# A change to a kernel

A Trainium2 kernel in raw Bass. Each change is traced through the code before it is run; then its result is given, and at the end why.

## The inputs

The reference program's inputs, by name, type and shape:

~~~text
x: float32 [1, 1024, 128]
ctx_1024: float32 [1, 6404, 128]
mask_1x1xSxS2_ik1: int32 [1, 1, 1024, 6404]
L0_attn_W_in: float32 [128, 4096]
L0_attn_b_in: float32 [4096]
L0_attn_W_out: float32 [1024, 128]
L0_attn_b_out: float32 [128]
L0_ffn_router_W: float32 [128, 8]
L0_ffn_router_b: float32 [8]
L0_ffn_W1: float32 [8, 128, 512]
L0_ffn_b1: float32 [8, 512]
L0_ffn_W2: float32 [8, 512, 128]
L0_ffn_b2: float32 [8, 128]
L1_attn_Wq: float32 [128, 1024]
L1_attn_Wk: float32 [128, 512]
L1_attn_Wv: float32 [128, 512]
L1_attn_Wo: float32 [1024, 128]
L1_xattn_Wv: float32 [8, 8]
L1_xattn_Wk: float32 [8, 8]
L1_xattn_Wq: float32 [8, 8]
L1_xattn_Wo: float32 [128, 128]
L1_xattn_bo: float32 [128]
L1_ffn_ln1_w: float32 [128]
L1_ffn_ln1_b: float32 [128]
L1_ffn_w_qkv: float32 [128, 384]
L1_ffn_w_proj: float32 [128, 128]
L1_ffn_ln2_w: float32 [128]
L1_ffn_ln2_b: float32 [128]
L1_ffn_gate_w: float32 [128, 8]
L1_ffn_gate_b: float32 [8]
L1_ffn_w1: float32 [8, 128, 512]
L1_ffn_w2: float32 [8, 512, 128]
~~~

## The kernel

This version passes the check below. Parts that the changes do not touch are left out, as marked.

~~~python
from contextlib import ExitStack, nullcontext
import numpy as np
import concourse.bass as bass
from concourse import mybir
from concourse.alu_op_type import AluOpType as ALU
F32 = mybir.dt.float32
BF16 = mybir.dt.bfloat16
I32 = mybir.dt.int32
ACT = mybir.ActivationFunctionType
AX = mybir.AxisListType
P = 128
T = 1024
HALF = 512
NT = T // P
KEYS = 6404
NC = -(-KEYS // P)
KPAD = NC * P
HEADS = 16
GROUPS = HEADS // 4
PAIRS = HEADS // 2
D0 = 64
D1 = 32
D8 = 8
# ... lines 24 to 30 left out
BOUND_LIMIT = 30.0
class Names:
    def __init__(self, nc, ctx, stage):
        self.nc, self.ctx, self.stage, self.sems = nc, ctx, stage, []
        ctx.callback(self.clear)
    def sem(self, name):
        self.sems.append(self.nc.alloc_semaphore(f"{self.stage}_{name}"))
        return self.sems[-1]
    def sb(self, name, shape, dt=F32):
        return self.ctx.enter_context(self.nc.sbuf_tensor(f"{self.stage}_{name}", shape, dt))
# ... lines 41 to 44 left out
                def _(pool):
                    self.nc.clear_and_free_semaphores(self.sems)
class Count:
    def __init__(self, eng, sem, base=0):
        self.eng, self.sem, self.base, self.n = eng, sem, base, 0
    def up(self, ins):
        ins.then_inc(self.sem, 1)
        self.n += 1
    def done(self):
        self.eng.wait_ge(self.sem, self.base + self.n)
def half(ap, h):
    return ap[:, h * HALF:(h + 1) * HALF]
# ... lines 57 to 66 left out
        Q = n.sb("Q", [P, 2, T])
        K = n.sb("K", [P, 2, T])
        sq = n.sb("sq", [P, 2, T])
        V = n.sb("V", [P, 2, NT, P])
# ... lines 71 to 75 left out
        rec = n.sb("rec", [P, T])
        wost = n.sb("wost", [P, 2, P])
        H = n.sb("H", [P, T])
        norms = n.sb("norms", [P, 34])
        rows = n.sb("rows", [P, 2])
        s_const, s_set = n.sem("const"), n.sem("set")
        s_w = [n.sem("w0"), n.sem("w1")]
# ... lines 83 to 85 left out
        s_dve = n.sem("dve")
# ... lines 87 to 90 left out
        s_pv = n.sem("pv")
# ... lines 92 to 314 left out
def layer_norm(nc, PS, name, onesd, resid, to, Y=None, bias=None, keep=None, also=None, scale=None, shift=None):
# ... lines 316 to 322 left out
        early = n.sb("early", [P, 1])
        s_set, s_z, s_mean, s_d, s_sq, s_var, s_ln, s_r, s_m, s_out = (
            n.sem(k) for k in ("set", "z", "mean", "d", "sq", "var", "ln", "r", "m", "out"))
# ... lines 326 to 355 left out
            def _(pe):
                for h in range(2):
                    if Y is not None:
                        pe.wait_ge(s_z, h + 1)
                    pe.matmul(PS[:, MEAN[h], :], onesd[:, :], half(src, h), start=True, stop=True).then_inc(s_mean, 1)
                for h in range(2):
                    pe.wait_ge(s_sq, h + 1)
                    pe.matmul(PS[:, VAR[h], :], onesd[:, :], half(sq, h), start=True, stop=True).then_inc(s_var, 1)
# ... lines 364 to 376 left out
def context_mlp(nc, PS, x, w, Y, cross):
    RING = 3
    STEPS = NC // RING
    W3 = RING * P
    assert NC % RING == 0 and STEPS == 2 * NT + 1 and Y == 6
    V, kmax, bad = cross["V"], cross["kmax"], cross["bad"]
# ... lines 383 to 386 left out
        W = n.sb("W", [P, 2 * P])
# ... lines 388 to 396 left out
        s_mask, s_looked, s_dve = n.sem("mask"), n.sem("looked"), n.sem("dve")
        s_w, s_c = n.sem("w"), [n.sem("c0"), n.sem("c1")]
# ... lines 399 to 403 left out
        s_rest = n.sem("rest")
        s_st = [n.sem("st0"), n.sem("st1")]
# ... lines 406 to 410 left out
        def flat(t):
            return t.rearrange("q a b -> q (a b)")
        with nc.Block() as block:
            @block.sync
            def _(sp):
                def load(i, b):
                    sp.wait_ge(s_out, 3 * i if not isinstance(i, int) or i else 1)
                    sp.dma_start(C[:, b, :, :], w["ctx"][bass.ds(RING * i, RING)].rearrange("c p f -> p c f")
                                 ).then_inc(s_c[b], 16)
                sp.dma_start(W[:, :], w["cross_w"][:, 0:2 * P]).then_inc(s_w, 16)
                steps(sp, load)
# ... lines 422 to 543 left out
def routed_mlp(nc, PS, name, x, ident, w, func, weighted):
    Y = (4, 6)
    with ExitStack() as ctx:
        n = Names(nc, ctx, name)
        W = n.sb("W", [P, 2, 2 * FF])
# ... lines 549 to 558 left out
        E = n.sb("E", [P, NT, EXPERTS])
        top = n.sb("top", [P, NT, 1])
        G = n.sb("G", [P, NT, EXPERTS])
        GT = n.sb("GT", [EXPERTS, T])
        s_small, s_w = n.sem("small"), [n.sem("w0"), n.sem("w1")]
        s_logits, s_dve, s_e, s_gates, s_gt, s_gtc = (n.sem(k) for k in ("logits", "dve", "e", "gates", "gt", "gtc"))
        s_h, s_a, s_y, s_comb = (n.sem(k) for k in ("h", "a", "y", "comb"))
        def flat(t):
            return t.rearrange("q a b -> q (a b)")
        with nc.Block() as block:
            @block.sync
            def _(sp):
                sp.dma_start(small[:, 0:320], w["small"]).then_inc(s_small, 16)
                for e in range(2):
                    sp.dma_start(W[:, e, :], w["experts"][e]).then_inc(s_w[e], 16)
                with sp.Fori(1, EXPERTS // 2) as i:
                    for k in range(2):
                        sp.wait_ge(s_y, (2 * i + k - 1) * FC + 2)
                        sp.dma_start(W[:, k, :], w["experts"][bass.ds(2 * i + k, 1)].rearrange("a p f -> (a p) f")
                                     ).then_inc(s_w[k], 16)
# ... lines 579 to 647 left out
            def _(dve):
# ... lines 649 to 667 left out
                gates = dve.tensor_tensor(G[:, :, :], L[:, :, :], top[:, :, :].to_broadcast(all8), ALU.is_equal)
                if weighted:
# ... lines 670 to 676 left out
                    gates = dve.tensor_tensor(G[:, :, :], G[:, :, :], top[:, :, :].to_broadcast(all8), ALU.mult)
# ... lines 678 to 693 left out
NARROW_BLOCKS = [[(i, j) for j in range(3) for i in range(3)]]
WIDE_BLOCKS = [[(0, 0), (0, 1), (1, 0)], [(1, 1), (0, 2), (2, 0)]]
def when(eng, flag, value):
    return nullcontext() if flag is None else eng.If(eng.value_load(flag[0:1, 0:1], min_val=0, max_val=1) == value)
def attention(nc, PS, name, w, wide, cus, scale, maxes, V, out, ident, identb, flag=None, early=None):
    d = D1 if wide else D8
    blocks = WIDE_BLOCKS if wide else NARROW_BLOCKS
    tiles = len(blocks)
    B = len(blocks[0]) * d
    EDGE = B // 32 * 32
# ... lines 704 to 709 left out
    NB = 3 if maxes else 2
    RING = 2 if maxes else 3
    UNROLL = 6
    with ExitStack() as ctx:
# ... lines 714 to 719 left out
        E = n.sb("E", [P, 2, 4, T])
        vst = n.sb("vst", [P, 2, per, 4, 32])
        ones = n.sb("ones", [P, 32])
        O = n.sb("O", [P, 1 if maxes else GROUPS, T])
# ... lines 724 to 728 left out
        s_set = [n.sem(f"set{b}") for b in range(NB)]
        s_vst = n.sem("vst")
# ... lines 731 to 733 left out
        s_s = n.sem("s")
        s_e = n.sem("e")
        s_pv = n.sem("pv")
        s_v = n.sem("v")
# ... lines 738 to 743 left out
        s_to = n.sem("to")
        s_ot = n.sem("ot")
        s_dve = n.sem("dve")
        def flat(t):
            return t.rearrange("q a b -> q (a b)")
# ... lines 749 to 770 left out
        with nc.Block() as block:
            @block.gpsimd
            def _(pool):
              with when(pool, flag, 1):
                if early is None:
                    for b in range(1, NB):
                        zero(pool, b)
# ... lines 778 to 935 left out
            def _(dve):
              with when(dve, flag, 1):
# ... lines 938 to 997 left out
                for sg in range(GROUPS * per):
# ... lines 999 to 1021 left out
                    else:
                        if g and maxes:
                            dve.wait_ge(s_to, 2 * g)
                        dve.wait_ge(s_pv, (sg + 1) * cus + 2)
                        dve.tensor_copy(O[:, 0 if maxes else g, :], flat(PS[:, 6:8, :])).then_inc(s_acc, 1)
                    if not wide and maxes:
                        divide(g)
                if wide:
                    for piece in range(8):
                        quotient(GROUPS * per - 1, piece)
# ... lines 1032 to 1043 stand in the diff
                    for t in range(NT):
                        last = pe.transpose(PS[:, 2 + t // 4, (t % 4) * P:(t % 4 + 1) * P], H[:, t, :], ident[:, :])
                    last.then_inc(s_t, 1)
                    pe.wait_ge(s_c, 1)
                for h in range(2):
                    for g in range(groups):
                        of = half(HT, h) if ident is not None else H[:, g, h * HALF:(h + 1) * HALF]
# ... lines 1051 to 1053 left out
            def _(dve):
                if ident is not None:
                    dve.wait_ge(s_t, 1)
                    dve.tensor_copy(HT[:, :], PS[:, 2:4, :].rearrange("q a b -> q (a b)")).then_inc(s_c, 1)
# ... lines 1058 to 1062 left out
        W = n.sb("W", [P, 2, 2 * P])
# ... lines 1064 to 1067 left out
        S = n.sb("S", [P, 2, T])
        R = n.sb("R", [P, 2, 2, T])
        parts = n.sb("parts", [P, 2, 3, T], BF16)
        s_w, s_v = [n.sem("w0"), n.sem("w1")], n.sem("v")
        s_eo, s_ta = n.sem("eo"), n.sem("ta")
        s_vals, s_prod, s_wo = n.sem("vals"), n.sem("prod"), n.sem("wo")
        s_left = [n.sem(f"left{r}") for r in range(3)]
        s_part = [n.sem(f"part{r}") for r in range(3)]
        s_st = [n.sem("st0"), n.sem("st1")]
        def flat(t):
            return t.rearrange("q a b -> q (a b)")
        with nc.Block() as block:
            @block.sync
            def _(sp):
                sp.dma_start(wv[:, :], w["wv"]).then_inc(s_v, 16)
                sp.dma_start(wo2[:, :, :], w["wo2"]).then_inc(s_v, 16)
                for o in range(OPS):
                    b = o % 2
                    if o >= 2:
                        sp.wait_ge(s_ta, 2 * (o - 1))
                    sp.dma_start(W[:, b, :], w["weq"][o]).then_inc(s_w[b], 16)
                    sp.dma_start(C[:, b, :, :], w["tables"][o]).then_inc(s_w[b], 16)
# ... lines 1090 to 1164 left out
def plain_operands(nc, PS, name, x, weights, q, k, V, wproj):
    with ExitStack() as ctx:
        n = Names(nc, ctx, name)
        R = n.sb("R", [P, 2, 3, T])
        parts = n.sb("parts", [P, 2, 3, T], BF16)
        W = n.sb("W", [P, 3 * P])
        s_w, s_qk, s_act, s_rest, s_v, s_vals, s_st = (n.sem(t) for t in ("w", "qk", "act", "rest", "v", "vals", "st"))
        with nc.Block() as block:
            @block.sync
            def _(sp):
                sp.dma_start(W[:, :], weights[:, 0:3 * P]).then_inc(s_w, 16)
                sp.dma_start(wproj[:, :], weights[:, 3 * P:4 * P]).then_inc(s_w, 16)
                for o, to in enumerate((q, k)):
                    sp.wait_ge(s_act, 3 * o + 3)
                    sp.dma_start(to.rearrange("r f t -> f r t"), parts[:, o, :, :]).then_inc(s_st, 16)
                sp.wait_ge(s_st, 32)
            @block.tensor
            def _(pe):
                pe.wait_ge(s_w, 32)
                for o in range(2):
                    for h in range(2):
                        last = pe.matmul(PS[:, 2 * o + h, :], W[:, o * P:(o + 1) * P], half(x, h), start=True, stop=True)
                    last.then_inc(s_qk, 1)
                for c in range(NT):
                    last = pe.matmul(PS[:, 4 + c // 4, (c % 4) * P:(c % 4 + 1) * P], x[:, c * P:(c + 1) * P],
                                     W[:, 2 * P:3 * P], start=True, stop=True, skip_group_check=True)
                last.then_inc(s_v, 1)
            @block.scalar
            def _(act):
                for o in range(2):
                    for r in range(3):
                        if r == 0:
                            act.wait_ge(s_rest, 3 * o + 1)
                        else:
                            act.wait_ge(s_rest, 3 * o + 1 + r)
                        act.activation(parts[:, o, r, :], R[:, o, r, :], ACT.Copy).then_inc(s_act, 1)
            @block.vector
            def _(dve):
                for o in range(2):
                    dve.wait_ge(s_qk, o + 1)
                    dve.tensor_copy(R[:, o, 0, :], PS[:, 2 * o:2 * o + 2, :].rearrange("q a b -> q (a b)")).then_inc(s_rest, 1)
                    for r in range(1, 3):
                        dve.wait_ge(s_act, 3 * o + r)
                        dve.wait_ge(s_rest, 3 * o + r)
                        dve.tensor_tensor(R[:, o, r, :], R[:, o, r - 1, :], parts[:, o, r - 1, :], ALU.subtract
                                          ).then_inc(s_rest, 1)
# ... lines 1211 to 1346 stand in the diff
        s_set, s_ld, s_mask = n.sem("set"), n.sem("ld"), n.sem("mask")
        s_bias = n.sem("bias")
        s_s, s_add = n.sem("s"), n.sem("add")
        s_top, s_sub = n.sem("top"), n.sem("sub")
        s_e, s_t, s_tc = n.sem("e"), n.sem("t"), n.sem("tc")
# ... lines 1352 to 1357 stand in the diff
                body(2 * i + 1, 1)
                body(2 * i + 2, 0)
        def tiles(eng, body, before=None):
# ... lines 1361 to 1365 left out
        loads = 16 * 2 * len(NARROW_BLOCKS[0])
        with nc.Block() as block:
            @block.sync
# ... lines 1369 to 1374 stand in the diff
                        for to, of, part in ((Q, w["q"], i), (K, w["k"], j)):
                            sp.dma_start(to[r * D8:(r + 1) * D8, :, :],
                                         of[part, bass.ds(g * 32, 32), :].rearrange("(j i) t -> i j t", i=D8)
                                         ).then_inc(s_ld, 16)
                def masks(g, t):
                    sp.wait_ge(s_bias, g * NT + t + 1)
                    sp.dma_start(mask[:, :], w["mask"][bass.ds(t * P, P), :]).then_inc(s_mask, 16)
                tiles(sp, masks, load)
            @block.tensor
            def _(pe):
              with when(pe, flag, 0):
                pe.sem_inc(s_pv, 2)
                pe.sem_inc(s_t, 2)
                def tile(g, t):
                    pe.wait_ge(s_ld, g * loads + loads)
                    for j in range(4):
                        u = (g * NT + t) * 4 + j
                        pe.wait_ge(s_add, u * STEPS + 2)
                        def scores(i, b):
                            pe.wait_ge(s_add, u * STEPS + i + 1)
                            pe.matmul(PS[:, b, 0:W3], Q[:, j, bass.ds(t * P, P)], K[:, j, bass.ds(i * W3, W3)],
                                      start=True, stop=True).then_inc(s_s, 1)
                        steps(pe, scores)
                        pe.wait_ge(s_o, u + 1)
                        def weigh(i, b):
# ... lines 1400 to 1406 left out
                            for c in range(3):
                                of = ET[:, b, c * P:(c + 1) * P]
                                pe.matmul(PS[:, 6, 0:D8], of, V[:, bass.ds(3 * i + c, 1), bass.ds(g * 32 + j * D8, D8)
                                                                ].rearrange("q a b -> q (a b)"),
                                          start=first and c == 0, stop=False, skip_group_check=True)
                                last = pe.matmul(PS[:, 7, 0:D8], of, ones[:, :], start=first and c == 0, stop=False,
                                                 skip_group_check=True)
# ... lines 1414 to 1419 stand in the diff
                act.sem_inc(s_e, 2)
                def tile(g, t):
                    for j in range(4):
                        u = (g * NT + t) * 4 + j
                        act.wait_ge(s_sub, u + 1)
                        act.wait_ge(s_t, u * STEPS + 2)
                        def exponentials(i, b):
                            act.wait_ge(s_t, u * STEPS + i + 1)
                            act.activation(E[:, b, :], S[:, bass.ds(i * W3, W3)], ACT.Exp, scale=CROSS_SCALE).then_inc(s_e, 1)
                        steps(act, exponentials)
                tiles(act, tile)
            @block.vector
            def _(dve):
              with when(dve, flag, 0):
                dve.sem_inc(s_add, 2)
                dve.sem_inc(s_tc, 2)
                dve.sem_inc(s_o, 1)
                dve.sem_inc(s_bias, 1)
                dve.memset(Q.rearrange("q a b -> q (a b)"), 0.0).then_inc(s_set, 1)
                dve.memset(K.rearrange("q a b -> q (a b)"), 0.0).then_inc(s_set, 1)
# ... lines 1440 to 1445 stand in the diff
                    dve.wait_ge(s_bias, g * NT + t + 2)
                    for j in range(4):
                        u = (g * NT + t) * 4 + j
                        dve.wait_ge(s_e, u * STEPS + 2)
                        def add(i, b):
                            at = bass.ds(i * W3, W3)
                            dve.wait_ge(s_s, u * STEPS + i + 1)
                            dve.tensor_tensor(S[:, at], PS[:, b, 0:W3], bias[:, at], ALU.add).then_inc(s_add, 1)
# ... lines 1454 to 1459 left out
                        def copy(i, b):
                            dve.wait_ge(s_t, u * STEPS + i + 3)
                            dve.wait_ge(s_pv, u * STEPS + i + 1)
                            dve.tensor_copy(ET[:, b, :], PS[:, 2 + b, 0:W3]).then_inc(s_tc, 1)
                        steps(dve, copy)
                        dve.wait_ge(s_pv, u * STEPS + STEPS + 2)
                        dve.reciprocal(rec[:, :], PS[:, 7, 0:1]).then_inc(s_rec, 1)
                        dve.wait_ge(s_rec, u + 1)
                        dve.tensor_scalar(out[:, bass.ds(t, 1), bass.ds(g * 32 + j * D8, D8)].rearrange("q a b -> q (a b)"),
# ... lines 1469 to 1492 stand in the diff
        normed = n.sb("normed", [P, T])
        xa = n.sb("xa", [P, T])
        xxa = n.sb("xxa", [P, T])
        layer_norm(nc, PS, "lastn1", onesd, x, normed, scale=cols[:, 2:3], shift=cols[:, 3:4])
        with ExitStack() as inner:
            m = Names(nc, inner, "lastat")
            V = m.sb("V", [P, NT, P])
            H = m.sb("H", [P, NT, P])
            wproj = m.sb("wproj", [P, P])
            w = {"q": nc.dram_tensor("last_q", (3, P, T), BF16).ap(), "k": nc.dram_tensor("last_k", (3, P, T), BF16).ap(),
                 "mrow": nc.dram_tensor("last_m", (GROUPS, 3 * 4 * NT, P), BF16).ap(),
# ... lines 1504 to 1510 left out
def decoder(nc, a, out):
    with ExitStack() as ctx:
        n = Names(nc, ctx, "all")
        PS = ctx.enter_context(nc.psum_tensor("banks", [P, 8, HALF], F32))
        x = n.sb("x", [P, T])
        onesd = n.sb("onesd", [P, P])
        ident = n.sb("ident", [P, P])
        identb = n.sb("identb", [P, P], BF16)
        cols = n.sb("cols", [P, 8])
# ... lines 1520 to 1522 left out
            def _(sp):
                sp.dma_start(x[:, :], a["xT"]).then_inc(s_in, 16)
                sp.dma_start(ident[:, :], a["ident"]).then_inc(s_in, 16)
                sp.dma_start(identb[:, :], a["identb"]).then_inc(s_in, 16)
                sp.dma_start(cols[:, :], a["cols"]).then_inc(s_in, 16)
                sp.wait_ge(s_in, 64)
            @block.vector
            def _(dve):
                dve.memset(onesd[:, :], 1.0 / P).then_inc(s_mem, 1)
                dve.wait_ge(s_mem, 1)
        distance_attention(nc, PS, x, a, 6)
        layer_norm(nc, PS, "ln1", onesd, x, x, Y=6, bias=cols[:, 0:1])
        cross = {"V": n.sb("crossV", [P, NC, P]), "kmax": n.sb("crosskmax", [P, NC // 3 + 1]), "bad": n.sb("bad", [P, 4]),
                 "k": nc.dram_tensor("cross_k", (3, P, KPAD), BF16).ap(),
                 "kaux": nc.dram_tensor("cross_kaux", (4, KPAD), BF16).ap()}
        context_mlp(nc, PS, x, a, 6, cross)
# ... lines 1539 to 1548 stand in the diff
            def _(sp):
                sp.dma_start(out, x[:, :]).then_inc(s_out, 16)
                sp.wait_ge(s_out, 16)
# ... lines 1552 to 1558 left out
    return np.concatenate([c.transpose(0, 2, 1), c], axis=2)
def _experts(w1, w2):
    w2 = w2.reshape(EXPERTS, FC, P, P).transpose(0, 2, 1, 3).reshape(EXPERTS, P, FF)
    return np.concatenate([w1, w2], axis=2)
# ... lines 1563 to 1575 left out
def _rotary(wq, wk, wv, wo):
# ... lines 1577 to 1584 left out
    tables = np.stack(tables).astype(np.float32).reshape(2, 2, GROUPS, P, T).transpose(0, 2, 3, 1, 4)
    wo = wo.reshape(GROUPS, P, 2, P).transpose(1, 2, 0, 3).reshape(P, 2, HALF)
    return {"rot_w": weights, "rot_tables": tables.reshape(2 * GROUPS, P, 2, T), "rot_wv": wv, "rot_wo": wo}
# ... lines 1588 to 1599 stand in the diff
            "kaux": np.repeat(np.array([[0], [1], [1], [1]]), KPAD, axis=1).astype(bf16),
            "identb": np.eye(P).astype(bf16)}
def _layout(inputs):
    f = {k: np.asarray(v) for k, v in inputs.items()}
    W = f["L0_attn_W_in"].reshape(P, PAIRS, 2, 4, D0)
# ... lines 1605 to 1610 left out
    rows = np.zeros((P, 2), np.float32)
    rows[64, 0] = rows[97, 1] = 1.0
# ... lines 1613 to 1646 left out
~~~

## The check

Each version is built for the chip and then run in the instruction-level simulator with its race detector on. The run must end, and the outputs must be finite and agree with the reference within bounds. A version can fail by a data race, a semaphore race, a deadlock, NaN or inf, wrong values, a read of memory that it has not written, or a refusal by the build. The simulator fills memory that was never written with NaN and refuses most reads of bytes that still belong to an earlier tile. The race detector takes semaphore waits and drains, with what follows from them, as order. Queue order serves between TensorE's matmuls and transposes, except in the row-tile case below; on another engine it does not order a compute instruction's write after an earlier compute instruction's read, whatever the distance. It also counts as data races, when nothing orders them, two engines on one PSUM bank and 32-partition quadrant, reads included; two matmuls from different row tiles of one tiling mode into one bank and quadrant; and two Pool instructions in which different Q7 cores both read or both write the same 16 partitions, the cores being counted from each operand's start partition. A wait on an engine's compute instruction covers its earlier compute instructions. Most reads of SBUF or PSUM bytes last written under another tensor's name are refused, padding included.

## Change 1, to the kernel above

~~~diff
--- before.py
+++ after.py
@@ -1032,12 +1032,16 @@
                 if not wide and not maxes:
                     for g in range(GROUPS):
                         divide(g)
-def project(nc, PS, name, weight, H, groups, ident=None):
+def project(nc, PS, name, weight, H, groups, ident=None, early=None):
     with ExitStack() as ctx:
         n = Names(nc, ctx, name)
         HT = n.sb("HT", [P, T])
         s_t, s_c, s_p = n.sem("t"), n.sem("c"), n.sem("p")
         with nc.Block() as block:
+            if early is not None:
+                @block.sync
+                def _(sp):
+                    early(sp)
             @block.tensor
             def _(pe):
                 if ident is not None:
@@ -1211,136 +1215,318 @@
                 dve.wait_ge(s_v, 1)
                 dve.tensor_copy(V[:, :, :], PS[:, 4:6, :].rearrange("q a (b c) -> q (a b) c", c=P)).then_inc(s_vals, 1)
                 dve.wait_ge(s_vals, 1)
-def rotary_attention(nc, PS, x, a, ident, identb):
+def rotary_attention(nc, PS, x, a, wo, H, ident, identb):
     with ExitStack() as ctx:
         n = Names(nc, ctx, "rot")
         V = n.sb("V", [P, NT, HALF])
-        wo = n.sb("wo", [P, HALF])
-        H = n.sb("H", [P, GROUPS, T])
         w = {"q": nc.dram_tensor("rot_q", (3, HALF, T), BF16).ap(), "k": nc.dram_tensor("rot_k", (3, HALF, T), BF16).ap(),
              "mrow": nc.dram_tensor("rot_m", (GROUPS, 3 * 4 * NT, P), BF16).ap(),
              "weq": a["rot_w"], "tables": a["rot_tables"], "wv": a["rot_wv"], "wo2": a["rot_wo"],
              "qaux": a["qaux"], "kaux": a["kaux"][:, 0:T]}
         rotary_operands(nc, PS, "rotop", x, w, V, wo)
         attention(nc, PS, "rotat", w, True, NT // 2, 0.5, True, V, H, ident, identb)
-        project(nc, PS, "rotpr", wo, H, GROUPS)
 CROSS_SCALE = 1.0 / float(np.sqrt(np.float32(P)))
-def cross_operands(nc, PS, name, x, w, cross, wo, Q, K, flag):
+CROSS_BLOCKS = [(0, 0), (0, 1), (1, 0), (1, 1), (0, 2), (2, 0)]
+CROSS_ROWS = len(CROSS_BLOCKS) * D8
+ROWS = CROSS_ROWS + 4
+class CrossTiles:
+    def __init__(self, nc, ctx, a, cross):
+        n = Names(nc, ctx, "crpre")
+        self.a, self.cross = a, cross
+        self.K = n.sb("K", [P, 4, KPAD], BF16)
+        self.wq = n.sb("wq", [P, P])
+        self.wq8 = n.sb("wq8", [P, PAIRS * P])
+        self.kh8 = n.sb("kh8", [P, PAIRS * P])
+        self.heads = n.sb("heads", [P, HEADS])
+        self.rows = n.sb("rows", [P, 3])
+        self.sel = n.sb("sel", [P, P])
+        self.wo = n.sb("wo", [P, GROUPS * P])
+        self.s_w = n.sem("w")
+        self.s_k = [n.sem("k0"), n.sem("k1")]
+    def keys(self, sp, g):
+        b = g % 2
+        for s in range(2):
+            for r, (_, j) in enumerate(CROSS_BLOCKS):
+                at = 64 * s + r * D8
+                of = self.cross["k"][j, g * 32:(g + 1) * 32, :].rearrange("(u s i) t -> s i u t", s=2, i=D8)
+                sp.dma_start(self.K[at:at + D8, 2 * b:2 * b + 2, :], of[s]).then_inc(self.s_k[b], 16)
+    def early(self, sp):
+        a = self.a
+        for to, of in ((self.wq, a["cross_w"][:, 2 * P:3 * P]), (self.wq8, a["cross_wq8"]), (self.kh8, a["cross_heads8"]),
+                       (self.heads, a["heads"]), (self.rows, a["cross_rows"]), (self.sel, a["cross_sel"]),
+                       (self.wo, a["cross_wo4"])):
+            sp.dma_start(to[:, :], of).then_inc(self.s_w, 16)
+        for g in range(2):
+            for s in range(2):
+                at = 64 * s + CROSS_ROWS
+                sp.dma_start(self.K[at:at + 4, 2 * g:2 * g + 2, :], self.cross["kaux"].unsqueeze(1).to_broadcast([4, 2, KPAD])
+                             ).then_inc(self.s_k[g], 16)
+            self.keys(sp, g)
+    LOADED = 16 * 7
+    AUX = 16 * 2
+    KEYS = 16 * 2 * len(CROSS_BLOCKS)
+def cross_main(nc, PS, name, x, cross, tiles, On, qf, flag):
+    PASSES = 2 * GROUPS
+    BLOCKS = 4 * NC
+    UNITS = BLOCKS // 3
+    STEPS = NC // 3
+    NE = 6
+    assert BLOCKS % 3 == 0 and NC % 3 == 0 and UNITS == 4 * STEPS
     bad = cross["bad"]
-    EDGE = 9 * D8 // 32 * 32
+    V = cross["V"]
+    K = tiles.K
+    X = {}
+    for ps in range(PASSES):
+        for e in (("sums",) if ps else ()) + (("a", "b") if ps + 1 < PASSES else ()) + (("top0", "top1", "bad") if ps == 0 else ()):
+            X[ps, e] = len(X)
+    def consumed(ps):
+        return sum(1 for q, _ in X if q <= ps)
+    def done(ps, c):
+        return ps * NC + c + 1
+    def last_unit(ps, c):
+        return (ps * BLOCKS + 4 * c + 3) // 3
+    def spare(ps):
+        return 6 + (ps + 1) % 2
     with ExitStack() as ctx:
         n = Names(nc, ctx, name)
-        W = n.sb("W", [P, P])
-        heads = n.sb("heads", [P, HEADS])
+        Q = n.sb("Q", [P, PAIRS, T], BF16)
+        E = n.sb("E", [P, NE, 3, HALF])
+        vst = n.sb("vst", [P, 3, 3, 4, 32])
+        qa = n.sb("qa", [P, T])
         kh = n.sb("kh", [P, HEADS])
-        qf = n.sb("qf", [P, 3, T])
-        qa = n.sb("qa", [P, T])
-        qp = n.sb("qp", [P, 3, T], BF16)
-        bf = n.sb("bf", [HEADS, 2, T])
-        bp = n.sb("bp", [HEADS, 3, T], BF16)
         one = n.sb("one", [P, 1])
         total = n.sb("total", [1, 2])
-        s_w, s_zero, s_k, s_ka = n.sem("w"), n.sem("zero"), n.sem("k"), n.sem("ka")
-        s_q, s_qp, s_qr, s_qa, s_st = (n.sem(t) for t in ("q", "qp", "qr", "qa", "st"))
-        s_kh, s_bound, s_b, s_bad, s_sum, s_dve = (n.sem(t) for t in ("kh", "bound", "b", "bad", "sum", "dve"))
+        tops = n.sb("tops", [HEADS, 2])
+        p0 = n.sb("p0", [P, 2, HALF], BF16)
+        rest = n.sb("rest", [P, 2, HALF])
+        p1 = n.sb("p1", [P, 2, HALF], BF16)
+        O = n.sb("O", [P, 2, HALF])
+        rec = n.sb("rec", [P, HALF])
+        s_set, s_kh = n.sem("set"), n.sem("kh")
+        s_qn, s_qa, s_qf, s_piece, s_q = (n.sem(k) for k in ("qn", "qa", "qf", "piece", "q"))
+        s_s, s_e, s_v, s_pv = (n.sem(k) for k in ("s", "e", "v", "pv"))
+        s_xp, s_xc, s_o, s_on, s_y, s_dve = (n.sem(k) for k in ("xp", "xc", "o", "on", "y", "dve"))
         def flat(t):
             return t.rearrange("q a b -> q (a b)")
-        def first_keys(eng, r):
-            part = NARROW_BLOCKS[0][r][1]
-            eng.dma_start(K[0][r * D8:(r + 1) * D8, 0, :, :],
-                          cross["k"][part, 0:4 * D8, :].rearrange("(j i) t -> i j t", i=D8)
-                          ).then_inc(s_k if r == len(NARROW_BLOCKS[0]) - 1 else s_ka, 16)
         with nc.Block() as block:
+            @block.gpsimd
+            def _(pool):
+                pool.memset(vst.rearrange("q a b c e -> q (a b c e)"), 1.0).then_inc(s_set, 1)
+                pool.memset(one[:, :], 1.0).then_inc(s_set, 1)
             @block.sync
             def _(sp):
-                sp.dma_start(W[:, :], w["cross_w"][:, 2 * P:3 * P]).then_inc(s_w, 16)
-                sp.dma_start(heads[:, :], w["heads"]).then_inc(s_w, 16)
-                sp.dma_start(wo[:, :], w["cross_wo"]).then_inc(s_w, 16)
-                sp.wait_ge(s_qp, 3)
-                sp.dma_start(cross["q"].rearrange("r f t -> f r t"), qp[:, :, :]).then_inc(s_st, 16)
-                sp.wait_ge(s_b, 5)
-                sp.dma_start(cross["mrow"].rearrange("r h t -> h r t"), bp[:, :, :]).then_inc(s_st, 16)
-                sp.wait_ge(s_st, 32)
+                for g in range(2, GROUPS):
+                    sp.wait_ge(s_s, 2 * UNITS * (g - 1))
+                    tiles.keys(sp, g)
             @block.tensor
             def _(pe):
-                pe.wait_ge(s_w, 48)
-                for h in range(2):
-                    last = pe.matmul(PS[:, 4 + h, :], W[:, :], half(x, h), start=True, stop=True)
-                last.then_inc(s_q, 1)
-                pe.wait_ge(s_kh, 1)
+                def piece(bank, pair, qh, part):
+                    if part == 0:
+                        return pe.matmul(PS[:, bank, :], tiles.wq8[:, pair * P:(pair + 1) * P], half(x, qh),
+                                         start=True, stop=False)
+                    return pe.matmul(PS[:, bank, :], tiles.kh8[:, pair * P:(pair + 1) * P], half(qa, qh),
+                                     start=False, stop=True)
+                def scores(ps, u):
+                    g, qh = ps // 2, ps % 2
+                    if u == 0:
+                        if qh == 0:
+                            pe.wait_ge(tiles.s_k[g % 2], tiles.AUX + tiles.KEYS * (g // 2 + 1))
+                        pe.wait_ge(s_q, 2 * (ps + 1))
+                    at = ps * UNITS + u
+                    if at >= 2:
+                        pe.wait_ge(s_e, at - 1)
+                    for k in range(3):
+                        c, j = (3 * u + k) // 4, (3 * u + k) % 4
+                        pair, s = j // 2, 64 * (j % 2)
+                        last = pe.matmul(PS[:, 3 * (at % 2) + k, :], K[s:s + ROWS, 2 * (g % 2) + pair, c * P:(c + 1) * P],
+                                         Q[s:s + ROWS, 2 * g + pair, qh * HALF:(qh + 1) * HALF], start=True, stop=True)
+                    last.then_inc(s_s, 1)
+                def values(ps, c):
+                    pe.wait_ge(s_e, last_unit(ps, c) + 1)
+                    if c % 3 == 0:
+                        pe.wait_ge(s_v, ps * STEPS + c // 3 + 1)
+                    if c == 0:
+                        if ps == 0:
+                            pe.wait_ge(s_qa, 2)
+                            pe.wait_ge(s_qf, 2)
+                        else:
+                            pe.wait_ge(s_xc, consumed(ps - 1))
+                    for j in range(4):
+                        at = ps * BLOCKS + 4 * c + j
+                        last = pe.matmul(PS[32 * j:32 * j + 32, 6 + ps % 2, :], vst[:, (ps * STEPS + c // 3) % 3, c % 3, j, :],
+                                         E[:, at // 3 % NE, at % 3, :], start=(c == 0), stop=(c == NC - 1),
+                                         skip_group_check=True)
+                    last.then_inc(s_pv, 1)
+                def extra(ps, u):
+                    if ps and u == 6:
+                        pe.wait_ge(s_o, ps)
+                        pe.wait_ge(s_xc, X[ps, "sums"])
+                        pe.matmul(PS[:, spare(ps), :], tiles.sel[:, :], O[:, (ps - 1) % 2, :], start=True, stop=True
+                                  ).then_inc(s_xp, 1)
+                        return True
+                    for e, p, at in (("a", 0, 12), ("b", 1, 24)):
+                        if (ps, e) in X and u in (at, at + 4):
+                            if u == at:
+                                pe.wait_ge(s_xc, X[ps, e])
+                            of = piece(spare(ps), 2 * ((ps + 1) // 2) + p, (ps + 1) % 2, (u - at) // 4)
+                            if u > at:
+                                of.then_inc(s_xp, 1)
+                            return True
+                    for h, at in ((0, 36), (1, 48)):
+                        if ps == 0 and u == at:
+                            pe.wait_ge(s_xc, X[0, f"top{h}"])
+                            pe.matmul(PS[0:HEADS, spare(0), :], kh[:, :], half(qa, h), start=True, stop=True).then_inc(s_xp, 1)
+                            return True
+                    if ps == 0 and u == 60:
+                        pe.wait_ge(s_xc, X[0, "bad"])
+                        pe.matmul(PS[0:1, spare(0), 0:3], one[:, :], bad[:, 0:3], start=True, stop=True).then_inc(s_xp, 1)
+                        return True
+                    if ps == PASSES - 1 and u in (20, 24, 28, 32):
+                        g = (u - 20) // 4
+                        if g == 0:
+                            pe.wait_ge(s_xc, len(X))
+                            pe.wait_ge(s_on, PASSES - 1)
+                        pe.matmul(PS[:, spare(ps), :], tiles.wo[:, g * P:(g + 1) * P], On[:, g, 0:HALF], start=(g == 0),
+                                  stop=(g == GROUPS - 1), skip_group_check=True)
+                        return True
+                    return False
+                pe.wait_ge(tiles.s_w, tiles.LOADED)
+                pe.matmul(PS[:, 6, :], tiles.wq[:, :], half(x, 0), start=True, stop=True).then_inc(s_qn, 1)
+                for p in range(2):
+                    piece(4 + p, p, 0, 0)
+                pe.wait_ge(s_kh, 2)
                 pe.wait_ge(s_qa, 1)
-                for h in range(2):
-                    last = pe.matmul(PS[0:HEADS, 6 + h, :], kh[:, :], half(qa, h), start=True, stop=True)
-                last.then_inc(s_bound, 1)
-                pe.wait_ge(s_bad, 1)
-                pe.matmul(PS[0:1, 0, 0:3], one[:, :], bad[:, 0:3], start=True, stop=True).then_inc(s_sum, 1)
-            @block.gpsimd
-            def _(pool):
-                for b in range(2):
-                    pool.memset(K[b][EDGE:P].rearrange("q a b c -> q (a b c)").bitcast(F32), 0.0).then_inc(s_zero, 1)
-                    if b == 0:
-                        pool.wait_ge(s_zero, 1)
-                        first_keys(pool, len(NARROW_BLOCKS[0]) - 1)
-                pool.wait_ge(s_zero, 2)
-                pool.wait_ge(s_k, 16)
+                for p in range(2):
+                    piece(4 + p, p, 0, 1).then_inc(s_piece, 1)
+                pe.matmul(PS[:, 7, :], tiles.wq[:, :], half(x, 1), start=True, stop=True).then_inc(s_qn, 1)
+                pe.wait_ge(s_set, 2)
+                gone = 0
+                for ps in range(PASSES):
+                    for u in range(UNITS):
+                        scores(ps, u)
+                        ready = gone < PASSES * NC and last_unit(gone // NC, gone % NC) <= ps * UNITS + u - 2
+                        if not extra(ps, u) and ready:
+                            values(gone // NC, gone % NC)
+                            gone += 1
+                while gone < PASSES * NC:
+                    values(gone // NC, gone % NC)
+                    gone += 1
+                pe.wait_ge(s_o, PASSES)
+                pe.matmul(PS[:, 0, :], tiles.sel[:, :], O[:, (PASSES - 1) % 2, :], start=True, stop=True).then_inc(s_xp, 1)
+                for g in range(GROUPS):
+                    if g == GROUPS - 1:
+                        pe.wait_ge(s_on, PASSES)
+                    last = pe.matmul(PS[:, 7, :], tiles.wo[:, g * P:(g + 1) * P], On[:, g, HALF:T], start=(g == 0),
+                                     stop=(g == GROUPS - 1), skip_group_check=True)
+                last.then_inc(s_y, 1)
             @block.scalar
             def _(act):
-                for r in range(len(NARROW_BLOCKS[0]) - 1):
-                    first_keys(act, r)
-                act.wait_ge(s_qr, 1)
-                act.activation(qa[:, :], qf[:, 0, :], ACT.Abs).then_inc(s_qa, 1)
-                for r in range(3):
-                    act.wait_ge(s_qr, r + 1)
-                    act.activation(qp[:, r, :], qf[:, r, :], ACT.Copy).then_inc(s_qp, 1)
-                act.wait_ge(s_ka, 16 * (len(NARROW_BLOCKS[0]) - 1))
+                for h in range(2):
+                    act.wait_ge(s_qn, h + 1)
+                    act.activation(half(qa, h), PS[:, 6 + h, :], ACT.Abs).then_inc(s_qa, 1)
+                for at in range(PASSES * UNITS):
+                    act.wait_ge(s_s, at + 1)
+                    if at >= NE:
+                        block_of = 3 * (at - NE) + 2
+                        act.wait_ge(s_pv, done(block_of // BLOCKS, block_of % BLOCKS // 4))
+                    act.activation(flat(E[:, at % NE, :, :]), flat(PS[:, 3 * (at % 2):3 * (at % 2) + 3, :]), ACT.Exp,
+                                   scale=CROSS_SCALE).then_inc(s_e, 1)
             @block.vector
             def _(dve):
                 own = Count(dve, s_dve)
-                own.up(dve.memset(one[:, :], 1.0))
-                for b in range(2):
-                    own.up(dve.memset(Q[b][EDGE:P].rearrange("q a b c -> q (a b c)").bitcast(F32), 0.0))
-                dve.wait_ge(s_w, 48)
-                dve.tensor_scalar(kh[:, :], heads[:, :], cross["kmax"][:, NC // 3:NC // 3 + 1], None, ALU.mult
-                                  ).then_inc(s_kh, 1)
-                dve.wait_ge(s_q, 1)
-                dve.tensor_copy(qf[:, 0, :], flat(PS[:, 4:6, :])).then_inc(s_qr, 1)
-                for r in range(2):
-                    dve.wait_ge(s_qp, r + 1)
-                    dve.wait_ge(s_qr, r + 1)
-                    dve.tensor_tensor(qf[:, r + 1, :], qf[:, r, :], qp[:, r, :], ALU.subtract).then_inc(s_qr, 1)
-                dve.wait_ge(s_bound, 1)
-                bounds = flat(PS[0:HEADS, 6:8, :])
-                dve.tensor_scalar(bp[:, 0, :], bounds, -1.0, None, ALU.mult).then_inc(s_b, 1)
-                own.up(dve.tensor_reduce(bad[0:HEADS, 2:3], bounds, AX.X, ALU.max))
-                dve.wait_ge(s_b, 1)
-                dve.scalar_tensor_tensor(bf[:, 0, :], bounds, -1.0, bp[:, 0, :], ALU.mult, ALU.subtract).then_inc(s_b, 1)
-                dve.wait_ge(s_b, 2)
-                dve.tensor_copy(bp[:, 1, :], bf[:, 0, :]).then_inc(s_b, 1)
-                dve.wait_ge(s_b, 3)
-                dve.tensor_tensor(bf[:, 1, :], bf[:, 0, :], bp[:, 1, :], ALU.subtract).then_inc(s_b, 1)
-                dve.wait_ge(s_b, 4)
-                dve.tensor_copy(bp[:, 2, :], bf[:, 1, :]).then_inc(s_b, 1)
-                own.done()
-                dve.tensor_scalar(bad[0:HEADS, 2:3], bad[0:HEADS, 2:3], BOUND_LIMIT / CROSS_SCALE, None, ALU.is_gt
-                                  ).then_inc(s_bad, 1)
-                dve.wait_ge(s_sum, 1)
-                own.up(dve.tensor_reduce(total[:, 0:1], PS[0:1, 0, 0:3], AX.X, ALU.add))
-                own.done()
-                own.up(dve.tensor_scalar(flag[:, :], total[:, 0:1], 0.0, None, ALU.is_equal))
-                own.done()
-def cross_general(nc, PS, name, w, V, out, ident, flag):
+                def split(bank, b, pair, qh):
+                    own.up(dve.tensor_scalar(p0[:, b, :], PS[:, bank, :], tiles.rows[:, 0:1], None, ALU.add))
+                    own.done()
+                    left = dve.scalar_tensor_tensor(rest[:, b, :], p0[:, b, :], tiles.rows[:, 1:2], PS[:, bank, :],
+                                                    ALU.mult, ALU.add)
+                    own.up(left)
+                    own.done()
+                    own.up(dve.tensor_copy(p1[:, b, :], rest[:, b, :]))
+                    own.done()
+                    dve.scalar_tensor_tensor(Q[:, pair, qh * HALF:(qh + 1) * HALF], p1[:, b, :], tiles.rows[:, 2:3],
+                                             rest[:, b, :], ALU.mult, ALU.add).then_inc(s_q, 1)
+                def stage(at):
+                    ps, k = at // STEPS, at % STEPS
+                    g = ps // 2
+                    if at >= 3:
+                        dve.wait_ge(s_pv, 3 * (at - 2))
+                    of = V[:, 3 * k:3 * k + 3, g * 32:(g + 1) * 32].rearrange("q a (b c) -> q a b c", c=D8)
+                    dve.tensor_copy(vst[:, at % 3, :, :, 0:D8], of).then_inc(s_v, 1)
+                def out_of(ps):
+                    dve.wait_ge(s_pv, done(ps, NC - 1))
+                    dve.tensor_copy(O[:, ps % 2, :], PS[:, 6 + ps % 2, :]).then_inc(s_o, 1)
+                def quotient(ps, bank):
+                    own.up(dve.reciprocal(rec[:, :], PS[:, bank, :]))
+                    own.done()
+                    dve.tensor_tensor(On[:, ps // 2, (ps % 2) * HALF:(ps % 2 + 1) * HALF], O[:, ps % 2, :], rec[:, :],
+                                      ALU.mult).then_inc(s_on, 1)
+                dve.wait_ge(tiles.s_w, tiles.LOADED)
+                top = cross["kmax"][:, NC // 3:NC // 3 + 1]
+                dve.tensor_scalar(tiles.kh8[:, :], tiles.kh8[:, :], top, None, ALU.mult).then_inc(s_kh, 1)
+                dve.tensor_scalar(kh[:, :], tiles.heads[:, :], top, None, ALU.mult).then_inc(s_kh, 1)
+                for p in range(2):
+                    dve.wait_ge(s_piece, p + 1)
+                    split(4 + p, p, p, 0)
+                dve.wait_ge(s_set, 2)
+                stage(0)
+                stage(1)
+                for h in range(2):
+                    dve.wait_ge(s_qa, h + 1)
+                    dve.tensor_copy(half(qf, h), PS[:, 6 + h, :]).then_inc(s_qf, 1)
+                for at in range(PASSES * STEPS):
+                    ps, k = at // STEPS, at % STEPS
+                    if at >= 2:
+                        stage(at)
+                    if ps and k == 2:
+                        out_of(ps - 1)
+                    if ps and k == 4:
+                        dve.wait_ge(s_xp, X[ps, "sums"] + 1)
+                        quotient(ps - 1, spare(ps))
+                        dve.wait_ge(s_on, ps)
+                        dve.sem_inc(s_xc, 1)
+                    for e, p, when_ in (("a", 0, 6), ("b", 1, 9)):
+                        if (ps, e) in X and k == when_:
+                            dve.wait_ge(s_xp, X[ps, e] + 1)
+                            split(spare(ps), p, 2 * ((ps + 1) // 2) + p, (ps + 1) % 2)
+                            dve.sem_inc(s_xc, 1)
+                    for h, when_ in ((0, 11), (1, 14)):
+                        if ps == 0 and k == when_:
+                            dve.wait_ge(s_xp, X[0, f"top{h}"] + 1)
+                            own.up(dve.tensor_reduce(tops[:, h:h + 1], PS[0:HEADS, spare(0), :], AX.X, ALU.max))
+                            own.done()
+                            if h:
+                                own.up(dve.tensor_reduce(bad[0:HEADS, 2:3], tops[:, :], AX.X, ALU.max))
+                                own.done()
+                                own.up(dve.tensor_scalar(bad[0:HEADS, 2:3], bad[0:HEADS, 2:3], BOUND_LIMIT / CROSS_SCALE,
+                                                         None, ALU.is_gt))
+                                own.done()
+                            dve.sem_inc(s_xc, 1)
+                    if ps == 0 and k == 16:
+                        dve.wait_ge(s_xp, X[0, "bad"] + 1)
+                        own.up(dve.tensor_reduce(total[:, 0:1], PS[0:1, spare(0), 0:3], AX.X, ALU.add))
+                        own.done()
+                        own.up(dve.tensor_scalar(flag[:, :], total[:, 0:1], 0.0, None, ALU.is_equal))
+                        own.done()
+                        dve.sem_inc(s_xc, 1)
+                out_of(PASSES - 1)
+                dve.wait_ge(s_xp, len(X) + 1)
+                quotient(PASSES - 1, 0)
+                dve.wait_ge(s_y, 1)
+def cross_general(nc, PS, name, w, V, tiles, qf, wo, wide, ident, flag):
     STEPS = NC // 3
     W3 = 3 * P
     B = 9 * D8
     with ExitStack() as ctx:
         n = Names(nc, ctx, name)
         Q = n.sb("Q", [P, 4, T], BF16)
-        K = n.sb("K", [P, 4, KPAD], BF16)
+        K = tiles.K
+        E, ET = (t[:, 0:2 * W3].rearrange("q (b f) -> q b f", b=2) for t in (tiles.wq8, tiles.kh8))
+        left, HT = wide[:, 0:2, :], wide[:, 2, :]
+        out = wide[:, 3, :].rearrange("q (t f) -> q t f", f=P)
+        parts = n.sb("parts", [P, 3, T], BF16)
         mask = n.sb("mask", [P, KEYS], I32)
         bias = n.sb("bias", [P, KPAD])
         S = n.sb("S", [P, KPAD])
-        E = n.sb("E", [P, 2, W3])
-        ET = n.sb("ET", [P, 2, W3])
         ones = n.sb("ones", [P, D8])
         top = n.sb("top", [P, 1])
         rec = n.sb("rec", [P, 1])
@@ -1352,6 +1538,8 @@
         s_pv = n.sem("pv")
         s_rec = n.sem("rec")
         s_o = n.sem("o")
+        s_part, s_st = n.sem("part"), n.sem("st")
+        s_turn, s_ht = n.sem("turn"), n.sem("ht")
         def steps(eng, body):
             body(0, 0)
             with eng.Fori(0, STEPS // 2) as i:
@@ -1369,6 +1557,9 @@
             def _(sp):
               with when(sp, flag, 0):
                 sp.wait_ge(s_set, 4)
+                sp.wait_ge(s_part, 5)
+                sp.dma_start(w["q"].rearrange("r f t -> f r t"), parts[:, :, :]).then_inc(s_st, 16)
+                sp.wait_ge(s_st, 16)
                 def load(g):
                     sp.wait_ge(s_o, g * (NT * 4) + 1)
                     for r, (i, j) in enumerate(NARROW_BLOCKS[0]):
@@ -1414,6 +1605,13 @@
                             last.then_inc(s_pv, 1)
                         steps(pe, weigh)
                 tiles(pe, tile)
+                pe.wait_ge(s_o, GROUPS * NT * 4 + 1)
+                for t in range(NT):
+                    last = pe.transpose(PS[:, 2 + t // 4, (t % 4) * P:(t % 4 + 1) * P], out[:, t, :], ident[:, :])
+                last.then_inc(s_turn, 1)
+                pe.wait_ge(s_ht, 1)
+                for h in range(2):
+                    pe.matmul(PS[:, 6 + h, :], wo[:, :], half(HT, h), start=True, stop=True)
             @block.scalar
             def _(act):
               with when(act, flag, 0):
@@ -1440,6 +1638,13 @@
                 dve.memset(ones[:, :], 1.0).then_inc(s_set, 1)
                 dve.memset(bias[:, KEYS:KPAD], PADDED).then_inc(s_set, 1)
                 dve.wait_ge(s_set, 4)
+                dve.tensor_copy(parts[:, 0, :], qf[:, :]).then_inc(s_part, 1)
+                for r in range(2):
+                    dve.wait_ge(s_part, 2 * r + 1)
+                    of = qf[:, :] if r == 0 else left[:, 0, :]
+                    dve.tensor_tensor(left[:, r, :], of, parts[:, r, :], ALU.subtract).then_inc(s_part, 1)
+                    dve.wait_ge(s_part, 2 * r + 2)
+                    dve.tensor_copy(parts[:, r + 1, :], left[:, r, :]).then_inc(s_part, 1)
                 def tile(g, t):
                     dve.wait_ge(s_mask, (g * NT + t) * 16 + 16)
                     dve.tensor_scalar(bias[:, 0:KEYS], mask[:, :], 0, MASKED, ALU.is_equal, ALU.mult).then_inc(s_bias, 1)
@@ -1469,24 +1674,23 @@
                                           PS[:, 6, 0:D8], rec[:, 0:1], None, ALU.mult).then_inc(s_o, 1)
                 tiles(dve, tile)
                 dve.wait_ge(s_o, GROUPS * NT * 4 + 1)
-def cross_attention(nc, PS, x, a, cross, ident, identb):
+                dve.wait_ge(s_turn, 1)
+                dve.tensor_copy(HT, PS[:, 2:4, :].rearrange("q a b -> q (a b)")).then_inc(s_ht, 1)
+def cross_attention(nc, PS, x, a, cross, tiles, On, ident):
     with ExitStack() as ctx:
         n = Names(nc, ctx, "cross")
-        H = n.sb("H", [P, NT, P])
         wo = n.sb("wo", [P, P])
         flag = n.sb("flag", [1, 1], I32)
-        cross["q"] = nc.dram_tensor("cross_q", (3, P, T), BF16).ap()
-        cross["mrow"] = nc.dram_tensor("cross_m", (3, HEADS, T), BF16).ap()
-        w = {"qaux": a["qaux"], "mask": a["mask"], **cross}
-        with ExitStack() as inner:
-            m = Names(nc, inner, "crin")
-            Q = [m.sb(f"Q{b}", [P, 1, 4, T], BF16) for b in range(2)]
-            K = [m.sb(f"K{b}", [P, 1, 4, KPAD], BF16) for b in range(2)]
-            cross_operands(nc, PS, "crop", x, a, cross, wo, Q, K, flag)
-            attention(nc, PS, "crat", w, False, NC, CROSS_SCALE, False, cross["V"], H, ident, identb, flag=flag,
-                      early=(Q, K))
-        cross_general(nc, PS, "crgen", w, cross["V"], H, ident, flag)
-        project(nc, PS, "crpr", wo, H, 1, ident)
+        qf = n.sb("qf", [P, T])
+        s_wo = n.sem("wo")
+        w = {"mask": a["mask"], "k": cross["k"], "q": nc.dram_tensor("cross_q", (3, P, T), BF16).ap()}
+        with nc.Block() as block:
+            @block.sync
+            def _(sp):
+                sp.dma_start(wo[:, :], a["cross_wo"]).then_inc(s_wo, 16)
+                sp.wait_ge(s_wo, 16)
+        cross_main(nc, PS, "crat", x, cross, tiles, On, qf, flag)
+        cross_general(nc, PS, "crgen", w, cross["V"], tiles, qf, wo, On, ident, flag)
 def last_block(nc, PS, x, a, onesd, ident, identb, cols):
     with ExitStack() as ctx:
         n = Names(nc, ctx, "last")
@@ -1539,10 +1743,16 @@
         layer_norm(nc, PS, "ln2", onesd, x, x, Y=6)
         routed_mlp(nc, PS, "moe0", x, ident, {"small": a["small0"], "experts": a["experts0"]}, ACT.Relu, True)
         layer_norm(nc, PS, "ln3", onesd, x, x, Y=0)
-        rotary_attention(nc, PS, x, a, ident, identb)
-        layer_norm(nc, PS, "ln4", onesd, x, x, Y=0)
-        cross_attention(nc, PS, x, a, cross, ident, identb)
-        layer_norm(nc, PS, "ln5", onesd, x, x, Y=0, bias=cols[:, 1:2])
+        with ExitStack() as mid:
+            m = Names(nc, mid, "mid")
+            wide = m.sb("wide", [P, GROUPS, T])
+            wo = m.sb("wo", [P, HALF])
+            rotary_attention(nc, PS, x, a, wo, wide, ident, identb)
+            tiles = CrossTiles(nc, mid, a, cross)
+            project(nc, PS, "rotpr", wo, wide, GROUPS, early=tiles.early)
+            layer_norm(nc, PS, "ln4", onesd, x, x, Y=0)
+            cross_attention(nc, PS, x, a, cross, tiles, wide, ident)
+        layer_norm(nc, PS, "ln5", onesd, x, x, Y=6, bias=cols[:, 1:2])
         last_block(nc, PS, x, a, onesd, ident, identb, cols)
         with nc.Block() as block:
             @block.sync
@@ -1588,12 +1798,27 @@
 def _cross(wk, wv, wq, wo):
     blocks = np.zeros((P, 3, P), wk.dtype)
     heads = np.zeros((P, HEADS), np.float32)
+    wq8 = np.zeros((P, HEADS, D0), np.float32)
+    heads8 = np.zeros((P, HEADS, D0), np.float32)
+    rows = np.zeros((2, D0, 3), np.float32)
+    sel = np.zeros((4, 32, 4, 32), np.float32)
+    wo4 = np.zeros((4, 32, GROUPS, P), np.float32)
     for h in range(HEADS):
         at = slice(h * D8, (h + 1) * D8)
         for i, m in enumerate((wk, wv, wq)):
             blocks[at, i, at] = m.T
         heads[at, h] = 1.0
-    return {"cross_w": blocks.reshape(P, 3 * P), "cross_wo": wo.T, "heads": heads}
+        wq8[at, h, 0:CROSS_ROWS] = np.tile(wq.T, (1, len(CROSS_BLOCKS)))
+        heads8[at, h, CROSS_ROWS + 1:ROWS] = -1.0
+        wo4[h % 4, 0:D8, h // 4] = wo.T[at]
+    for r in range(ROWS):
+        part = CROSS_BLOCKS[r // D8][0] if r < CROSS_ROWS else r - CROSS_ROWS - 1
+        rows[:, r] = (1, 1, 0) if r == CROSS_ROWS else (0, -(part > 0), -(part > 1))
+    for j in range(4):
+        sel[j, D8, j] = 1.0
+    return {"cross_w": blocks.reshape(P, 3 * P), "cross_wo": wo.T, "heads": heads, "cross_wq8": wq8.reshape(P, PAIRS * P),
+            "cross_heads8": heads8.reshape(P, PAIRS * P), "cross_rows": rows.reshape(P, 3), "cross_sel": sel.reshape(P, P),
+            "cross_wo4": wo4.reshape(P, GROUPS * P)}
 def _aux():
     bf16 = mybir.dt.np(BF16)
     return {"qaux": np.repeat(np.array([[1], [0], [0], [0]]), T, axis=1).astype(bf16),
~~~

### Trace

1. Hunks.
- `project` gains `early`, run on sync.
- `rotary_attention` takes `wo` and `H` from outside and loses its `project` call.
- `CrossTiles` adds `K`, `wq`, `wq8`, `kh8`, `heads`, `rows`, `sel`, `wo`, plus `s_w` and `s_k[2]`.
- `cross_main` replaces `cross_operands` and `attention`. Scores use banks 0-5. Banks 6/7 take values and extras.
- `cross_general` borrows `K`, `wq8`, `kh8` and `wide`, splits `qf` itself, and projects into banks 6/7.
- `decoder` adds `mid`, and ln5 reads Y=6.
- `_cross` builds five new arrays.

2. Constants: NC=51, BLOCKS=204, UNITS=68, STEPS=17, PASSES=8, ROWS=52. All asserts hold.

3. Is K loaded before use? `early` adds 2 aux DMAs and 12 key DMAs per buffer: 32+192=224. PE waits AUX+KEYS*(g//2+1): 224 for g=0,1 and 416 for g=2,3. These are full sums, so partial DMA increments cannot satisfy them early. A reload for g=2 waits `s_s` 136, the end of passes 0 and 1. For g=3 it is 272, the end of passes 2 and 3. Rows read are 0-51 and 64-115; keys fill 48 of each and aux four. `s_w` gets 7*16=112=LOADED. These semaphores and tiles live in `mid`, so the close of `project` clears neither.

4. Operand legality and row tiles. `K[s:s+ROWS]` starts at 0 or 64, both legal row starts. Blocks j and j+1 come from different row tiles: can they meet in one bank? Within a unit k picks three different banks. Unit at+2 returns to the same banks only after `pe.wait_ge(s_e, at - 1)`, the exponential of unit at-2. For at=2 that is 1, for at=543 it is 542. The startup pieces in banks 4/5 are read by `split`, and unit 0 waits `s_q` 2. That also orders the scores behind those matmuls.

5. The E ring. ACT at=6 waits for block 2, `done(0,0)`=1. At=7 waits for block 5, c=1, so 2. At=543 reuses unit 537: block 1613, pass 7, block 185, c=46, so 404. PE must issue each of these before it needs that exponential. Value c=0 has last unit 1, so it goes at u=3, c=1 at u=4, c=2 at u=5. u=6 is free in pass 0, an extra otherwise; c=3 follows at u=7. Scores(at) needs exp(at-2), which needs a c ending by unit at-7, ready at unit at-5. An extra delays by one trip, and values take only three trips in four, so the backlog stays within that margin, the run u=20,24,28,32 of pass 7 included.

6. Do the previous pass's values leave the spare bank in time? c=50 ends in unit 67, so it is issued by about u=1 or 2 of the next pass. At u=6 PE waits `s_o` ps. DVE reaches `out_of(ps-1)` at k=2, where `stage` asks for 51*ps, the same values already issued. No cycle.

7. Extras by hand. Sums at u=6; DVE k=4 needs `s_pv` 51ps+6, c=5, issued by about u=9. "a" at u=12 waits for that `s_xc`. "a" completes at u=16; k=6 needs c=11, about u=17-19, before "b" at u=24. "b" completes at u=28; k=9 needs c=20, about u=29, before top0 at u=36. k=11 needs c=26, about u=37, before u=48. k=14 needs c=35, about u=49, before u=60. k=16 needs c=41. Each wait points to work PE has already issued. DVE pausing at k=9 has staged c up to 29, more than PE needs to reach u=28.

8. First extra: `X[0,"a"]` is 0, so that wait is empty, yet bank 7 holds the second raw query half. Could it be overwritten? `values(0,0)` at u=3 precedes it on PE and waits `s_qa` 2 and `s_qf` 2, which closes both readers. DVE's `qf` copy itself waits `s_qa`, keeping ACT and DVE apart on that bank.

9. Values bank in pass ps is the spare of ps-1. `values(ps,0)` waits `s_xc >= consumed(ps-1)`, and every `sem_inc(s_xc)` follows an `own.done()` or `wait_ge(s_on, ps)` covering the PSUM readers. In `split` the last instruction reads only SBUF.

10. DVE reuse. The last operation of `split` reads `rest` and `p1` with only an `s_q` increment. The next write to the same `rest[b]` comes after a later `own.done()`, and a wait on a later DVE instruction covers earlier ones. `p0` had its own `done`. `O`: PE's read is covered by `s_xp` and DVE's by `s_on`; reading `O` in `quotient` follows the reciprocal's wait. `rec` is covered by `s_on`. `vst` slot at%3 waits `s_pv` 3*(at-2), the exact end of stage at-3. The Pool memset is covered by `s_set` 2 on both PE and DVE.

11. Final projection. Bank 6 in pass 7 waits all of `s_xc` and `s_on` 7, so On's first halves are complete for g=0..3. Bank 7 is rewritten after `s_o` 8. Bank 0 takes sums after that wait, which implies all exponentials ended. `s_xp` reaches len(X)+1. g=3 of the second half waits `s_on` 8. Results sit in 6 and 7, as ln5's Y=6 requires.

12. Arithmetic. Row 48: PSUM 0, p0=1, rest=1, Q=1, multiplying `kaux` row 0. Rows 49-51 hold the three parts of minus the bound, against ones. Part rows give p0, remainder, second remainder. `sel` takes row 32j+8, a ones column, to 32 outputs. `wo4` is zero outside rows 0-7 of each 32, where On is finite. The six block pairs drop only terms of second-order remainders.

13. `scalar_tensor_tensor` in `split` has one PSUM tensor; the Trainium skill's PSUM page allows one for VectorE. ACT and DVE alone evacuate; Pool touches SBUF only.

14. `cross_general`: `s_part` goes 1..5 and sync waits 5, then `s_st` 16 before loading Q. K and Q are zeroed first. `wide` parts are written before reads. The transposes into banks 2/3 wait for the last `s_o`, and `s_turn`/`s_ht` close the copy. When flag is 1 this is skipped and banks 6/7 stay. With an extreme bound, `cross_main` now runs anyway and a sum could underflow; the input is not printed.

15. Space, `cross_main`: base 5408, cross 26200, mid 18432, tiles 63564, cross_attention 4612, own 76372: 194588. `cross_general` at its peak: 5408+26200+18432+63564+4612=118216, own 8192+6144+25616+26112+26112+40=92216, total 210432. The Trainium skill's SBUF page gives about 208 KiB usable, leaving about 2,400. Lines 1520 to 1522 are not printed, but `s_in`, `s_mem`, the Block and the sync decorator must stand there.

16. Weighing: nothing printed fails. The remaining doubts are the tight space in `cross_general` and underflow for inputs with a large bound. The riskiest new access is the shared bank 7 in pass 0, closed by `pe.wait_ge(s_qf, 2)` ahead of the first extra. The forecast is a pass.

Verdict before the run: it passes the check (chance of passing: 75 in 100).

### Result

The version passed the check. It also gave the right result on a Trainium2 chip.

## Why change 1 passed

A near version failed with a data race:

~~~text
PsumBankConflict: PSUM bank conflict (core 0): DVE READ(banks) and the earlier Activation READ(banks) both use PSUM bank 7, partitions 0-31, and nothing orders them: the earlier instruction is Activation instruction #390 and engine DVE is only synchronized with Activation instructions through #389.
Prior Instruction I-10939 : ACT Activation wait:S[crat_qn]>=2 out=[dt.float32@crat_qa_set+512:[[1024, 128], [1, 512]]] in=[dt.float32@banks_set+3584:[[4096, 128], [1, 512]], 0, 1, 0] func=ActivationFunctionType.Abs  update:S[crat_qa]++1
[cut]
~~~

From that version to this one:

~~~diff
--- before.py
+++ after.py
@@ -1472,5 +1472,5 @@
                 stage(1)
                 for h in range(2):
-                    dve.wait_ge(s_qn, h + 1)
+                    dve.wait_ge(s_qa, h + 1)
                     dve.tensor_copy(half(qf, h), PS[:, 6 + h, :]).then_inc(s_qf, 1)
                 for at in range(PASSES * STEPS):
~~~

The easiest place to break is the start-up of `cross_main`, where two engines read the same raw query halves. ACT takes `ACT.Abs` of `PS[:, 6 + h, :]`, and DVE copies the same banks into `qf`. Neither writes PSUM, yet both use banks 6 and 7. The check and the Trainium skill's PSUM page both count two different engines on one bank and 32-partition quadrant as a conflict, reads included.

The line `dve.wait_ge(s_qa, h + 1)` puts each copy behind the `Abs` that increments `s_qa`. The near version waited on `s_qn`, which says only that the matmul had finished, so both readers could start together. Its message names exactly this pair: the DVE read against the Activation read with `wait:S[crat_qn]>=2`, bank 7.

DVE being synchronized "through #389" is likely the first `Abs`. PE waits `s_qa` 1 before the second pieces, and DVE waits `s_piece`, so bank 6 was ordered already. Only the second half lacked an order.

The next user of these banks is also held: `values(0, 0)` waits `s_qa` 2 and `s_qf` 2 before PE overwrites bank 6, and the first extra in bank 7 follows it on PE. The version ran correctly on a chip; the near version on a chip is not run.

The trace in hindsight. The forecast was right. Step 8 decides it: it states that the `qf` copy waits `s_qa`, keeping ACT and DVE apart on one bank, which is precisely what the near version lacked. Step 16 names the `s_qf` wait for bank 7 as the riskiest closure; the near version shows the ACT and DVE pair was the fragile one. Step 4 slips in one index: `pe.wait_ge(s_e, at - 1)` stands in front of unit at, which returns to the banks of unit at-2, and not in front of unit at+2; its values 1 and 542 hold, and so does its conclusion. The recount agrees: 224 and 416 for the keys, 404 for the last E wait, 194588 and 210432 bytes. Step 15 guesses at lines 1520 to 1522. The result settles that the build found space and that the tested input's values were right; whether that input reaches an extreme bound is not printed, so underflow stays open.

To carry over. When two engines both read one PSUM bank and 32-partition quadrant after a matmul, check that the second reader waits on the first reader's semaphore, or on later work that itself waited for it, and not merely on the matmul's.
